# A change to a kernel

A Trainium2 kernel in Tile. Each change is traced through the code before it is run; then its result is given, and at the end why.

## The inputs

The reference program's inputs, by name, type and shape:

~~~text
x: float32 [8, 8, 256, 256]
L0_conv_fc0_w: float32 [4, 10, 4]
L0_conv_fc0_b: float32 [40]
L0_conv_w_w: float32 [4, 4, 10, 10]
L0_conv_w_b: float32 [4, 40]
L0_conv_sp_w1: float32 [4, 4, 10, 10, 12, 12, 2]
L0_conv_sp_w2: float32 [4, 4, 10, 10, 12, 12, 2]
L0_conv_betas: float32 [4, 4]
L0_conv_fc1_w: float32 [4, 128, 10]
L0_conv_fc1_b: float32 [512]
L0_conv_fc2_w: float32 [4, 2, 128]
L0_conv_fc2_b: float32 [8]
~~~

## The kernel

This version passes the check below. Lines that stand in the diff are not repeated here, as marked.

~~~python
from contextlib import ExitStack
import numpy as np
import concourse.bass as bass
import concourse.tile as tile
from concourse import mybir
from concourse.masks import make_identity
from concourse._compat import with_exitstack
F32 = mybir.dt.float32
AF = mybir.ActivationFunctionType
ALU = mybir.AluOpType
AX = mybir.AxisListType
PSUM = bass.MemoryType.PSUM
NB = 8
C = 8
HW = 256
NPIX = HW * HW
G = 4
WID = 10
NM = 12
HID = 128
EPS = 1e-5
# ... lines 22 to 79 stand in the diff
    def softplus(t, n, name):
        e = const.tile([128, n], F32, tag=f"{name}_e", name=f"{name}_e")
        nc.vector.tensor_scalar(e, t, -1.0, None, ALU.mult)
        nc.vector.tensor_tensor(e, e, t, ALU.max)
        nc.scalar.activation(e, e, AF.Exp, scale=-1.0)
        nc.vector.tensor_scalar(e, e, 1.0, None, ALU.add)
        nc.scalar.activation(e, e, AF.Ln)
        sp = const.tile([128, n], F32, tag=f"{name}_sp", name=f"{name}_sp")
        nc.vector.tensor_scalar(sp, t, 0.0, None, ALU.max)
        nc.vector.tensor_tensor(sp, sp, e, ALU.add)
        nc.vector.tensor_scalar(sp, sp, 1e-20, None, ALU.max)
        rs = const.tile([128, n], F32, tag=f"{name}_rs", name=f"{name}_rs")
        nc.vector.tensor_scalar(rs, sp, 1.1, None, ALU.mult)
# ... lines 93 to 111 stand in the diff
            nc.vector.bn_stats(st[:, i, :], c)
        mv = sb.tile([128, 2], F32, tag="mv", name=f"mv_{name}")
        nc.vector.bn_aggr(mv, st.rearrange("p n s -> p (n s)"))
        p = ps_a(f"p_st_{name}")
        mm(p[:, 0:1], grp, mv[:, 0:1], start=True, stop=True)
        mr = sb.tile([128, 2], F32, tag="mr", name=f"mr_{name}")
        nc.vector.tensor_copy(mr[:, 0:1], p[:, 0:1])
# ... lines 119 to 151 stand in the diff
                        xn[:, r + i // 2, 128 * (i % 2) : 128 * (i % 2 + 1)], ident,
                    )
                nc.vector.tensor_copy(
                    xt[:, :, r : r + 2, :], t.rearrange("p (r f c) -> p f r c", r=2, f=2)
                )
            for i in range(2):
                p = ps_a(f"p_a0_{b}_{half}_{i}")
                for f in range(2):
                    mm(p[:32, :], fw[:, f, :], xt[:, f, 4 * i : 4 * i + 4, :],
                       start=f == 0, stop=f == 1)
                r0 = 8 * half + 4 * i
                nc.vector.tensor_copy(
# ... lines 164 to 170 stand in the diff
                a0[:32, 8 * i : 8 * (i + 1), :].rearrange("p c r -> p (c r)"), ident[:32, :32],
# ... lines 172 to 195 stand in the diff
            )
        nc.vector.tensor_reduce(
# ... lines 198 to 237 stand in the diff
        return bt
# ... lines 239 to 260 stand in the diff
        nc.vector.tensor_tensor(f[:, 0], s[0][:, :, :, 0, :], s[1][:, :, :, 1, :], ALU.subtract)
        nc.vector.tensor_tensor(f[:, 1], s[0][:, :, :, 1, :], s[1][:, :, :, 0, :], ALU.add)
        for q in range(4):
            pq = slice(32 * q, 32 * q + 32)
            for z, slot, part, sign in ((0, 0, 0, 1.0), (0, 1, 1, 1.0), (1, 0, 1, -1.0), (1, 1, 0, 1.0)):
                k0 = 12 * slot + 3 * q
                dst = fz[z][pq, :, :, k0 : k0 + 3].rearrange("p o g k -> p k g o")
                if z == 0:
                    nc.vector.tensor_copy(dst, f[pq, part])
# ... lines 270 to 379 stand in the diff
            return act
        def second(rb, act, acc):
            for g in range(G):
# ... lines 383 to 398 stand in the diff
                        second(*late)
                        if late[0] == 15:
                            residual(t - 1, late[2])
                    late = (rb, act, acc)
            if t == 4:
                between()
        second(*late)
        residual(7, late[2])
        return x1
    def dilate(b, x1):
        mr = group_stats([x1[:, 1 + r, 1 : HW + 1] for r in range(16)], f"y{b}")
        for lo, hi in ((1, 113), (113, 128)):
            nc.sync.dma_start(x1[lo:hi, 0, 1 : HW + 1], x1[lo - 1 : hi - 1, 16, 1 : HW + 1])
            nc.sync.dma_start(x1[lo - 1 : hi - 1, 17, 1 : HW + 1], x1[lo:hi, 1, 1 : HW + 1])
        nc.vector.tensor_scalar(x1[:, 0, :], x1[:, 0, :], edge[:, 0:1], None, ALU.min)
# ... lines 414 to 420 stand in the diff
            nc.vector.tensor_tensor(o, m[:, 0:4], m[:, 1:5], ALU.max)
            nc.vector.tensor_tensor(o, o, m[:, 2:6], ALU.max)
            nc.vector.tensor_scalar(o, o, mr[:, 0:1], mr[:, 1:2], ALU.subtract, ALU.mult)
            nc.vector.tensor_scalar(o[:, :, 0:1], o[:, :, 0:1], PAD, None, ALU.max)
            nc.vector.tensor_scalar(o[:, :, HW - 1 : HW], o[:, :, HW - 1 : HW], PAD, None, ALU.max)
            if r == 0:
                nc.vector.tensor_scalar(o[:, 0, :], o[:, 0, :], edge[:, 2:3], None, ALU.max)
            if r == 12:
                nc.vector.tensor_scalar(o[:, 3, :], o[:, 3, :], edge[:, 3:4], None, ALU.max)
# ... lines 430 to 482 stand in the diff
        f = np.fft.fft2(v.astype(np.float64))[kx][:, :NM].reshape(2 * NM, 4, 3).transpose(1, 0, 2)
        xe[:, : 2 * NM, 0, :, :, 2 + j] = f.real[..., None]
# ... lines 485 to 527 stand in the diff
    }
def kernel(**inputs):
    import concourse.bacc as bacc
    from concourse.bass_utils import run_bass_kernel_spmd as run
    given = {k.replace("L0_conv_", ""): np.asarray(v) for k, v in inputs.items()}
    arrays = {f"in_{k}": np.ascontiguousarray(v) for k, v in {**_tables(), **_layout(**given)}.items()}
    n_img = given["x"].shape[0]
    nc = bacc.Bacc("TRN2", target_bir_lowering=False, num_devices=1)
    aps = {
        k[3:]: nc.dram_tensor(k, v.shape, mybir.dt.from_np(v.dtype), kind="ExternalInput").ap()
        for k, v in arrays.items()
    }
    out = nc.dram_tensor("out", (n_img, C, NPIX), F32, kind="ExternalOutput").ap()
    with tile.TileContext(nc) as tc:
        fno_dilate_kernel(tc, aps, out)
    r = run(nc, [arrays], core_ids=[0])
    return r.results[0]["out"].reshape(n_img, C, HW, HW)
~~~

## The check

Each version is built for the chip and then run in the instruction-level simulator with its race detector on. The run must end, and the outputs must be finite and agree with the reference within bounds. A version can fail by a data race, a semaphore race, a deadlock, NaN or inf, wrong values, a read of memory that it has not written, or a refusal by the build. The simulator fills memory that was never written with NaN and refuses most reads of bytes that still belong to an earlier tile. Tile gives a tile its slot at its first write; tiles of one tag take their slots in the order in which the code first writes them, while other ready work may be reordered; a deadlock over slots is found when the kernel is built.

## Change 1, to the kernel above

~~~diff
--- before.py
+++ after.py
@@ -22,58 +22,63 @@
 PAD = -2.0
 BIG = 3.0e38
 NBLK = 3
-BR = 86
-START = (0, 85, 170)
-CH = 4
-DR = 8
+NCH = 11
+NQ = 4
+CS = 2 * NCH
+PIX = 2 * HW
 @with_exitstack
 def fno_dilate_kernel(ctx: ExitStack, tc: tile.TileContext, a: dict, out: bass.AP):
     nc = tc.nc
     mm = nc.tensor.matmul
+    PE = mybir.EngineType.PE
     const = ctx.enter_context(tc.tile_pool(name="const", bufs=1))
     sb = ctx.enter_context(tc.tile_pool(name="sb", bufs=2))
-    ps = ctx.enter_context(tc.tile_pool(name="ps", bufs=2, space=PSUM))
+    ps = ctx.enter_context(tc.tile_pool(name="ps", bufs=4, space=PSUM))
     def ps_z(name):
-        return ps.tile([128, 2, 512], F32, tag="z", bufs=3, name=name)
+        return ps.tile([128, 2, 512], F32, tag="z", name=name)
     def ps_a(name):
-        return ps.tile([128, 512], F32, tag="a", bufs=2, name=name)
-    ps_t = ps_a
+        return ps_z(name)[:, 0, :]
+    def part(i):
+        return slice(32 * i, 32 * i + 32)
     def load(name, shape):
         t = const.tile(list(shape), F32, tag=f"c_{name}", name=f"c_{name}")
         nc.sync.dma_start(t, a[name])
         return t
     def load_x(b):
-        t = sb.tile([128, 4096], F32, tag="x", name=f"x_{b}")
+        t = sb.tile([128, 4096], F32, tag="x", bufs=1, name=f"x_{b}")
         nc.sync.dma_start(t, a["x"][b].rearrange("c (p f) -> (c p) f", p=16))
         return t
     x_tiles = {0: load_x(0)}
     ident = const.tile([128, 128], F32, tag="ident", name="ident")
     make_identity(nc, ident)
     grp = load("grp", (128, 128))
-    grpx = load("grpx", (128, 24))
     fw = load("fw", (128, 2, 32))
+    fw8 = load("fw8", (128, 8, 32))
     eh0 = load("eh0", (128, 3, 2, 32))
     xe = load("xe", (128, 6, G, 5))
     wext = const.tile([128, G, WID, 5], F32, tag="c_wext", name="c_wext")
     nc.sync.dma_start(wext.rearrange("p g o j -> p (g o j)"), a["wext"].partition_broadcast(128))
-    cosg = load("cosg", (128, NBLK * BR))
-    sing = load("sing", (128, NBLK * BR))
-    binv = load("binv", (128, HW))
-    eh = load("eh", (BR, 3, NBLK, 32))
+    cosg = load("cosg", (128, NBLK * NQ * CS))
+    sing = load("sing", (128, NBLK * NQ * CS))
+    binv = load("binv", (128, 4, HW))
+    eh_f = load("eh_f", (NQ * CS, 3, NBLK, 32))
+    eh_q = load("eh_q", (128, 3, NBLK, 32))
     beta_p = load("beta_p", (128, 4))
     beta_a = const.tile([128, 4 * G], F32, tag="c_beta_a", name="c_beta_a")
     nc.sync.dma_start(beta_a, a["beta"].partition_broadcast(128))
-    bias = load("bias", (128, 4))
-    fc0 = load("fc0", (128, 29))
-    wt = load("wt", (128, 4, 128))
+    bias3 = load("bias3", (128, 1))
+    fc0x = load("fc0x", (128, 6))
+    fc0c = load("fc0c", (128, 3))
+    wbd = load("wbd", (128, WID, G))
+    wbias = load("wbias", (1, 4, WID, G))
+    wt = load("wt", (128, 4, G, 32))
     w1 = load("w1", (128, NBLK, HID))
     w2 = load("w2", (128, G, 47))
     b2 = load("b2", (128, 1))
     edge = load("edge", (128, 4))
-    h = const.tile([128, BR * HW], F32, tag="h", name="h")
-    gz = [const.tile([128, CH, 128], F32, tag=f"gz{i}", name=f"gz{i}") for i in range(2)]
-    for t in gz:
-        nc.gpsimd.memset(t, 0.0)
+    h = const.tile([128, NCH, NQ, PIX], F32, tag="h", name="h")
+    for c in range(NCH):
+        nc.gpsimd.memset(h[:, c], 0.0)
     fz = [const.tile([128, WID, G, 32], F32, tag=f"fz{i}", name=f"fz{i}") for i in range(2)]
     for t in fz:
         nc.gpsimd.memset(t, 0.0)
@@ -93,19 +98,44 @@
         nc.vector.reciprocal(rs, rs)
         return sp, rs
     sp_p, rs_p = softplus(beta_p, 4, "bp")
-    _, rs_a = softplus(beta_a, 4 * G, "ba")
-    spb = const.tile([128, 4], F32, tag="spb", name="spb")
-    nc.vector.tensor_tensor(spb, sp_p, bias, ALU.mult)
-    for l in range(1, 4):
-        nc.vector.tensor_scalar(wt[:, l, :], wt[:, l, :], rs_p[:, l - 1 : l], None, ALU.mult)
+    sp_a, rs_a = softplus(beta_a, 4 * G, "ba")
+    io = const.tile([128, 4 * G], F32, tag="io", name="io")
+    nc.vector.tensor_copy(io[:, 0:4], sp_a[:, 0:4])
+    nc.vector.tensor_tensor(io[:, 4:12], sp_a[:, 4:12], rs_a[:, 0:8], ALU.mult)
+    nc.vector.tensor_copy(io[:, 12:16], rs_a[:, 8:12])
     nc.vector.tensor_scalar(w1, w1, sp_p[:, 3:4], None, ALU.mult)
     for g in range(G):
         nc.vector.tensor_scalar(w2[:, g, :], w2[:, g, :], rs_a[:, 12 + g : 13 + g], None, ALU.mult)
-    wc = const.tile([32, 128], F32, tag="wc", name="wc")
-    p = ps_a("p_wc")
-    mm(p[:29, :128], fc0, wt[:, 0, :], start=True, stop=True)
-    nc.vector.tensor_copy(wc[:29, :], p[:29, :128])
-    def group_stats(chunks, name, want_x=False):
+    wc = const.tile([128, 32], F32, tag="wc", name="wc")
+    p = ps_z("p_wc")
+    for g in range(G):
+        mm(p[32 * g : 32 * g + 6, 0, :32], fc0x[part(g), :], wt[part(g), 0, g, :], start=True, stop=True)
+    mm(p[:3, 1, : WID * G], fc0c, wbd.rearrange("p o g -> p (o g)"), start=True, stop=True)
+    nc.gpsimd.memset(wc, 0.0)
+    for g in range(G):
+        gs = slice(32 * g, 32 * g + 6)
+        nc.vector.tensor_scalar(wc[gs, :], p[gs, 0, :32], sp_p[gs, 0:1], None, ALU.mult)
+    cv = const.tile([3, WID, G], F32, tag="cv", name="cv")
+    nc.vector.tensor_tensor(
+        cv, p[:3, 1, : WID * G].rearrange("p (o g) -> p o g", o=WID),
+        sp_a[:3, 0:4].unsqueeze(1).to_broadcast([3, WID, G]), ALU.mult,
+    )
+    for l in range(3):
+        nc.vector.tensor_tensor(
+            fz[0][0:1, :, :, 24 + l], wbias[:, l],
+            sp_a[0:1, 4 * l : 4 * l + 4].unsqueeze(1).to_broadcast([1, WID, G]), ALU.mult,
+        )
+    nc.vector.tensor_tensor(fz[0][0:1, :, :, 24], fz[0][0:1, :, :, 24], cv[0:1], ALU.add)
+    nc.sync.dma_start(fz[0][24:25, :, :, 24], cv[1:2])
+    nc.sync.dma_start(fz[0][0:1, :, :, 28], cv[2:3])
+    nc.vector.tensor_tensor(
+        wt, wt, io.rearrange("p (l g) -> p l g", l=4).unsqueeze(3).to_broadcast([128, 4, G, 32]), ALU.mult,
+    )
+    nc.vector.tensor_tensor(
+        wext.rearrange("p g o j -> p g (o j)"), wext.rearrange("p g o j -> p g (o j)"),
+        io[:, 0:4].unsqueeze(2).to_broadcast([128, G, 5 * WID]), ALU.mult,
+    )
+    def group_stats(chunks, name):
         n = len(chunks)
         st = sb.tile([128, n, 6], F32, tag="bn", name=f"bn_{name}")
         for i, c in enumerate(chunks):
@@ -119,33 +149,23 @@
         d = sb.tile([128, 1], F32, tag="d", name=f"d_{name}")
         nc.vector.tensor_tensor(d, mv[:, 0:1], mr[:, 0:1], ALU.subtract)
         nc.vector.scalar_tensor_tensor(mv[:, 1:2], d, d, mv[:, 1:2], ALU.mult, ALU.add)
-        def finish(dst, lhs, m):
-            q = ps_a(f"p_sv_{name}_{m}")
-            mm(q[:m, 0:1], lhs, mv[:, 0:1], start=True, stop=True)
-            mm(q[:m, 1:2], lhs, mv[:, 1:2], start=True, stop=True)
-            nc.vector.tensor_copy(dst[:m, 0:1], q[:m, 0:1])
-            nc.vector.tensor_scalar(dst[:m, 1:2], q[:m, 1:2], EPS, None, ALU.add)
-            nc.scalar.activation(dst[:m, 1:2], dst[:m, 1:2], AF.Sqrt)
-            nc.vector.reciprocal(dst[:m, 1:2], dst[:m, 1:2])
-        finish(mr, grp, 128)
-        if not want_x:
-            return mr
-        mx = sb.tile([32, 2], F32, tag="mx", name=f"mx_{name}")
-        finish(mx, grpx, 24)
-        return mr, mx
+        q = ps_a(f"p_sv_{name}")
+        mm(q[:, 0:1], grp, mv[:, 1:2], start=True, stop=True)
+        nc.vector.tensor_scalar(mr[:, 1:2], q[:, 0:1], EPS, None, ALU.add)
+        nc.scalar.activation(mr[:, 1:2], mr[:, 1:2], AF.Sqrt)
+        nc.vector.reciprocal(mr[:, 1:2], mr[:, 1:2])
+        return mr
     def spectrum_x(b):
         x = x_tiles[b]
-        mr, mx = group_stats([x[:, 512 * i : 512 * (i + 1)] for i in range(8)], f"x{b}", True)
+        mr = group_stats([x[:, 512 * i : 512 * (i + 1)] for i in range(8)], f"x{b}")
         a0 = sb.tile([128, 128, 16], F32, tag="A", bufs=1, name=f"a0_{b}")
         for half in range(2):
-            xn = sb.tile([128, 8, HW], F32, tag="w", name=f"xn_{b}_{half}")
-            nc.vector.tensor_scalar(
-                xn.rearrange("p r w -> p (r w)"), x[:, 2048 * half : 2048 * (half + 1)],
-                mr[:, 0:1], mr[:, 1:2], ALU.subtract, ALU.mult,
-            )
-            xt = sb.tile([128, 2, 8, 128], F32, tag="w", name=f"xt_{b}_{half}")
+            xn = x[:, 2048 * half : 2048 * (half + 1)]
+            nc.vector.tensor_scalar(xn, xn, mr[:, 0:1], mr[:, 1:2], ALU.subtract, ALU.mult)
+            xn = xn.rearrange("p (r w) -> p r w", r=8)
+            xt = sb.tile([128, 2, 8, 128], F32, tag="ht", name=f"xt_{b}_{half}")
             for r in range(0, 8, 2):
-                t = ps_t(f"p_xt_{b}_{half}_{r}")
+                t = ps_a(f"p_xt_{b}_{half}_{r}")
                 for i in range(4):
                     nc.tensor.transpose(
                         t[:, 128 * i : 128 * (i + 1)],
@@ -164,7 +184,7 @@
                     a0[:32, :, r0 : r0 + 4], p[:32, :].rearrange("p (r c) -> p c r", r=4)
                 )
         x2 = sb.tile([128, C, 2, 32], F32, tag="xs", name=f"x2_{b}")
-        t = ps_t(f"p_x2_{b}")
+        t = ps_a(f"p_x2_{b}")
         for i in range(16):
             nc.tensor.transpose(
                 t[:, 32 * i : 32 * (i + 1)],
@@ -172,24 +192,21 @@
             )
         nc.vector.tensor_copy(x2.rearrange("p c f k -> p (c f k)"), t)
         p = ps_a(f"p_xs_{b}")
-        for q in range(4):
-            for part in range(2):
-                n = 0
-                for term in range(2):
-                    for f in range(2):
-                        mm(p[32 * q : 32 * q + 32, 24 * part : 24 * part + 24],
-                           eh0[:, spectrum_table(part, term), f, :],
-                           x2[:, :, f, 12 * term + 3 * q : 12 * term + 3 * q + 3],
-                           start=n == 0, stop=n == 3)
-                        n += 1
+        for k in range(2):
+            for n in range(4):
+                term, f = n // 2, n % 2
+                for q in range(4):
+                    mm(p[part(q), 24 * k : 24 * k + 24], eh0[:, spectrum_table(k, term), f, :],
+                       x2[:, :, f, 12 * term + 3 * q : 12 * term + 3 * q + 3],
+                       start=n == 0, stop=n == 3)
         xe4 = xe.rearrange("p (s k) g j -> p s g j k", s=2)
-        for part in range(2):
+        for k in range(2):
             nc.vector.tensor_copy(
-                xe4[:, part, :, 0:2, :],
-                p[:, 24 * part : 24 * part + 24].rearrange("p (g j k) -> p g j k", g=G, j=2),
+                xe4[:, k, :, 0:2, :],
+                p[:, 24 * k : 24 * k + 24].rearrange("p (g j k) -> p g j k", g=G, j=2),
             )
         bt = sb.tile([128, 2, 3, G, WID], F32, tag="B", bufs=1, name=f"B_{b}_0")
-        prod = sb.tile([128, 6, G, WID, 5], F32, tag="w", name=f"prod_{b}")
+        prod = sb.tile([128, 6, G, WID, 5], F32, tag="ht", name=f"prod_{b}")
         for i in range(6):
             nc.vector.tensor_tensor(
                 prod[:, i], wext, xe[:, i].unsqueeze(2).to_broadcast([128, G, WID, 5]), ALU.mult
@@ -198,40 +215,50 @@
             bt.rearrange("p s k g o -> p (s k g o)"),
             prod.rearrange("p i g o j -> p (i g o) j"), AX.X, ALU.add,
         )
-        return bt, mx
-    def spectrum_table(part, term):
-        return 0 if part == term else (1 if part == 0 else 2)
-    def spectrum_h(b, l, at_w):
-        rows = sb.tile([128, NBLK * WID, G, 32], F32, tag="big", bufs=1, name=f"AT_{b}_{l}")
-        for j0 in range(0, NBLK * WID, 4):
-            n = min(4, NBLK * WID - j0)
-            t = ps_t(f"p_at_{b}_{l}_{j0}")
-            for i in range(n):
-                nc.tensor.transpose(t[:BR, 128 * i : 128 * (i + 1)], at_w[:, :, j0 + i], ident)
-            dst = rows[:BR, j0 : j0 + n].rearrange("p j g k -> p (j g k)")
-            if (j0 // 4) % 2 == 0:
-                nc.vector.tensor_copy(dst, t[:BR, : 128 * n])
-            else:
-                nc.scalar.copy(dst, t[:BR, : 128 * n])
+        return bt, mr
+    def spectrum_table(k, term):
+        return 0 if k == term else (1 if k == 0 else 2)
+    def spectrum_h(b, l, at):
+        rows = sb.tile([128, NBLK * WID * 128], F32, tag="big", bufs=1, name=f"AT_{b}_{l}")
+        if l % 2 == 1:
+            view = rows.rearrange("p (i g k) -> p i g k", g=G, k=32)
+            for j0 in range(0, NBLK * WID, 8):
+                n = min(8, NBLK * WID - j0)
+                t = ps_z(f"p_at_{b}_{l}_{j0}")
+                for i in range(n):
+                    nc.tensor.transpose(
+                        t[: NQ * CS, i // 4, 128 * (i % 4) : 128 * (i % 4 + 1)],
+                        at[:, :, :, j0 + i], ident)
+                dst = rows[: NQ * CS, 128 * j0 : 128 * (j0 + n)]
+                src = t[: NQ * CS].rearrange("p u w -> p (u w)")[:, : 128 * n]
+                if (j0 // 8) % 2 == 0:
+                    nc.vector.tensor_copy(dst, src)
+                else:
+                    nc.scalar.copy(dst, src)
+            eh, m = eh_f, NQ * CS
+            read = lambda blk, k0: view[:m, WID * blk : WID * (blk + 1), :, k0 : k0 + 3]
+        else:
+            view = rows.rearrange("p (g i k) -> p i g k", g=G, k=32)
+            for i in range(4):
+                cut = at[:, NBLK * WID * i : NBLK * WID * (i + 1), :]
+                over = bass.AP(cut.tensor, cut.offset, [cut.ap[0], cut.ap[1], [1, 32]])
+                nc.vector.transpose(rows[:, 960 * i : 960 * (i + 1)].rearrange("p (i r) -> p i r", r=32), over)
+            eh, m = eh_q, 128
+            read = lambda blk, k0: view[:m, WID * blk : WID * (blk + 1), :, k0 : k0 + 3]
         p = ps_a(f"p_b_{b}_{l}")
-        for q in range(4):
-            for part in range(2):
-                n = 0
-                for term in range(2):
-                    for blk in range(NBLK):
-                        k0 = 12 * term + 3 * q
-                        mm(p[32 * q : 32 * q + 32, 120 * part : 120 * part + 120],
-                           eh[:, spectrum_table(part, term), blk, :],
-                           rows[:BR, WID * blk : WID * (blk + 1), :, k0 : k0 + 3],
-                           start=n == 0, stop=n == 2 * NBLK - 1)
-                        n += 1
+        for k in range(2):
+            for n in range(2 * NBLK):
+                term, blk = n // NBLK, n % NBLK
+                for q in range(4):
+                    mm(p[part(q), 120 * k : 120 * k + 120], eh[:, spectrum_table(k, term), blk, :],
+                       read(blk, 12 * term + 3 * q), start=n == 0, stop=n == 2 * NBLK - 1)
         bt = sb.tile([128, 2, 3, G, WID], F32, tag="B", bufs=1, name=f"B_{b}_{l}")
-        s = rs_a[:, 4 * (l - 1) : 4 * l]
-        for part in range(2):
+        s = io[:, 4 * l : 4 * l + 4]
+        for part_ in range(2):
             for k in range(3):
                 nc.vector.tensor_tensor(
-                    bt[:, part, k].rearrange("p g i -> p i g"),
-                    p[:, 120 * part : 120 * part + 120].rearrange(
+                    bt[:, part_, k].rearrange("p g i -> p i g"),
+                    p[:, 120 * part_ : 120 * part_ + 120].rearrange(
                         "p (i g k) -> p i g k", i=WID, g=G)[:, :, :, k],
                     s.unsqueeze(1).to_broadcast([128, WID, G]), ALU.mult,
                 )
@@ -239,22 +266,22 @@
     def load_sw(b, l):
         tiles = []
         for k in range(3):
-            t = sb.tile([128, G, 2 * WID, WID], F32, tag="sw", name=f"sw_{b}_{l}_{k}")
+            t = sb.tile([128, G, 2 * WID, WID], F32, tag="xs", name=f"sw_{b}_{l}_{k}")
             nc.sync.dma_start(t.rearrange("p g m i -> p (g m i)"), a["spw"][l, k])
             tiles.append(t)
         return tiles
     def mix(b, l, bt):
-        s = [sb.tile([128, 3, G, 2, WID], F32, tag="xs", name=f"S{i}_{b}_{l}") for i in range(2)]
+        s = [sb.tile([128, 3, G, 2, WID], F32, tag=f"S{i}", bufs=1, name=f"S{i}_{b}_{l}") for i in range(2)]
         sw = load_sw(b, l)
         for k in range(3):
-            for part in range(2):
-                pr = sb.tile([128, G, 2 * WID, WID], F32, tag="w", name=f"pr_{b}_{l}_{k}_{part}")
+            for k2 in range(2):
+                pr = sb.tile([128, G, 2 * WID, WID], F32, tag="ht", name=f"pr_{b}_{l}_{k}_{k2}")
                 nc.vector.tensor_tensor(
-                    pr, sw[k], bt[:, part, k].unsqueeze(2).to_broadcast([128, G, 2 * WID, WID]),
+                    pr, sw[k], bt[:, k2, k].unsqueeze(2).to_broadcast([128, G, 2 * WID, WID]),
                     ALU.mult,
                 )
                 nc.vector.tensor_reduce(
-                    s[part][:, k].rearrange("p g s o -> p (g s o)"),
+                    s[k2][:, k].rearrange("p g s o -> p (g s o)"),
                     pr.rearrange("p g m i -> p (g m) i"), AX.X, ALU.add,
                 )
         f = sb.tile([128, 2, 3, G, WID], F32, tag="F", bufs=1, name=f"F_{b}_{l}")
@@ -270,110 +297,127 @@
                 else:
                     nc.scalar.activation(dst, f[pq, part], AF.Copy, scale=sign)
     def rows_of(b, l):
-        gt = sb.tile([128, BR, 32], F32, tag="big", bufs=1, name=f"G_{b}_{l}")
+        even = l % 2 == 0
+        gt = sb.tile([128, NQ * CS, 32], F32, tag="big" if even else "A", bufs=1, name=f"G_{b}_{l}")
         nc.gpsimd.memset(gt[:, :, NBLK * WID :], 0.0)
         gv = gt[:, :, : NBLK * WID].rearrange("p r (n o) -> p o n r", n=NBLK)
+        m = NBLK * NQ * CS
         for o in range(0, WID, 2):
             p = ps_z(f"p_g_{b}_{l}_{o}")
             for u in range(2):
-                q = p[:, u, : NBLK * BR]
+                q = p[:, u, :m]
                 mm(q, fz[0][:, o + u].rearrange("p g k -> p (g k)"), cosg, start=True, stop=False)
                 mm(q, fz[1][:, o + u].rearrange("p g k -> p (g k)"), sing, start=False, stop=True)
-            src = p[:, :, : NBLK * BR].rearrange("p u (n r) -> p u n r", n=NBLK)
+            src = p[:, :, :m].rearrange("p u (n r) -> p u n r", n=NBLK)
             if (o // 2) % 2 == 0:
                 nc.vector.tensor_copy(gv[:, o : o + 2], src)
             else:
                 nc.scalar.copy(gv[:, o : o + 2], src)
-        return gt
-    def layer(b, l, gt, mx=None):
-        at_w = None
-        if l < 3:
-            at_w = sb.tile([128, BR, 32], F32, tag="A", bufs=1, name=f"A_{b}_{l}")
+        gt = gt.rearrange("p (f r) o -> p f r o", f=NQ)
+        if even:
+            return gt
+        z = sb.tile([128, NQ, CS, 32], F32, tag="big", bufs=1, name=f"Z_{b}_{l}")
+        for g in range(G):
+            for j in range(NQ):
+                nc.sync.dma_start(z[part(j), g], gt[part(g), j])
+        return z
+    def layer(b, l, z, mr=None):
+        at = None
+        if l == 1:
+            at = sb.tile([128, G * NBLK * WID + 1, 24], F32, tag="A", bufs=1, name=f"A_{b}_{l}")
+            nc.gpsimd.memset(at[:, :, CS:], 0.0)
+            nc.gpsimd.memset(at[:, G * NBLK * WID], 0.0)
+        elif l < 3:
+            at = sb.tile([128, NQ, CS, 32], F32, tag="A", bufs=1, name=f"A_{b}_{l}")
         ht = {}
-        def transform(r0, n):
-            for r in range(r0, r0 + n, 2):
-                if r % DR == 0:
-                    ht[0] = sb.tile([128, 2, DR, 128], F32, tag="w", name=f"ht_{b}_{l}_{r}")
-                t = ps_t(f"p_ht_{b}_{l}_{r}")
-                for i in range(4):
-                    c0 = (r + i // 2) * HW + 128 * (i % 2)
-                    nc.tensor.transpose(t[:, 128 * i : 128 * (i + 1)], h[:, c0 : c0 + 128], ident)
-                s = r % DR
-                nc.vector.tensor_copy(
-                    ht[0][:, :, s : s + 2, :], t.rearrange("p (r f c) -> p f r c", r=2, f=2)
-                )
-            r1 = r0 + n
-            if r1 % DR == 0 or r1 == BR:
-                m = DR if r1 % DR == 0 else BR % DR
-                p = ps_a(f"p_aw_{b}_{l}_{r1}")
-                for f in range(2):
-                    for g in range(G):
-                        gs = slice(32 * g, 32 * g + 32)
-                        mm(p[gs, : 32 * m], fw[:, f, :], ht[0][:, f, :m, gs],
-                           start=f == 0, stop=f == 1)
-                nc.vector.tensor_copy(
-                    at_w[:, r1 - m : r1, :].rearrange("p r c -> p (r c)"), p[:, : 32 * m]
-                )
-        lag = None
-        for k, r0 in enumerate(range(0, BR, CH)):
-            n = min(CH, BR - r0)
-            if l == 0:
-                xs = sb.tile([32, CH * HW], F32, tag="xs", name=f"xs_{b}_{k}")
-                for blk in range(NBLK):
-                    c0 = (START[blk] + r0) * HW
+        def turn(c):
+            if c % 2 == 0:
+                ht[0] = sb.tile([128, 2, NQ, 2, 8, 32], F32, tag="ht", name=f"ht_{b}_{l}_{c}")
+            nc.vector.transpose(
+                ht[0][:, c % 2].rearrange("p f s v i -> p (f s v i)"),
+                h[:, c].rearrange("p f w -> p (f w)"),
+            )
+            return (ht[0], c // 2, 2) if c % 2 == 1 else ((ht[0], c // 2, 1) if c == NCH - 1 else None)
+        def transform(t, d, n):
+            m = 2 * n * NBLK * WID
+            pair = [ps_z(f"p_d_{b}_{l}_{d}_{i}") for i in range(2)]
+            for v in range(8):
+                for f in range(NQ):
+                    for q in range(NQ):
+                        mm(pair[q // 2][part(f), q % 2, :m], fw8[part(q), v, :],
+                           t[part(q), :n, f, :, v, : NBLK * WID], start=v == 0, stop=v == 7)
+            for i in range(2):
+                src = pair[i][:, :, :m]
+                if l == 1:
+                    dst = at[:, : G * NBLK * WID].rearrange("p (q i) r -> p q i r", q=NQ)[
+                        :, 2 * i : 2 * i + 2, :, 4 * d : 4 * d + 2 * n]
+                    src = src.rearrange("p q (r i) -> p q i r", i=NBLK * WID)
+                else:
+                    dst = at[:, 2 * i : 2 * i + 2, 4 * d : 4 * d + 2 * n, : NBLK * WID]
+                    src = src.rearrange("p q (r i) -> p q r i", i=NBLK * WID)
+                if i == 0:
+                    nc.vector.tensor_copy(dst, src)
+                else:
+                    nc.scalar.copy(dst, src)
+        if l == 0:
+            for c in range(NCH):
+                for g in range(G):
                     nc.sync.dma_start(
-                        xs[8 * blk : 8 * blk + 8, : n * HW], a["x"][b][:, c0 : c0 + n * HW]
-                    )
-                nc.sync.dma_start(xs[24:29, : n * HW], a["grid"][:, r0 * HW : (r0 + n) * HW])
-                nc.vector.tensor_scalar(
-                    xs[:24, : n * HW], xs[:24, : n * HW], mx[:24, 0:1], mx[:24, 1:2],
-                    ALU.subtract, ALU.mult,
-                )
-            z = gz[k % 2]
-            for g in range(G):
-                gs = slice(32 * g, 32 * g + 32)
-                nc.gpsimd.tensor_copy(z[gs, :n, gs], gt[gs, r0 : r0 + n, :])
-            p = ps_z(f"p_z_{b}_{l}_{k}")
-            for i in range(n // 2):
-                c0 = 2 * i * HW
-                if l == 0:
-                    mm(p[:, i, :], wc[:29, :], xs[:29, c0 : c0 + 2 * HW], start=True, stop=False)
-                else:
-                    mm(p[:, i, :], wt[:, l, :], h[:, r0 * HW + c0 : r0 * HW + c0 + 2 * HW],
-                       start=True, stop=False)
-                for r in range(2):
-                    mm(p[:, i, HW * r : HW * (r + 1)], z[:, 2 * i + r, :], binv,
-                       start=False, stop=r == 1)
-            dst = h[:, r0 * HW : (r0 + n) * HW]
-            src = p[:, : n // 2, :].rearrange("p i w -> p (i w)")
+                        h[32 * g : 32 * g + 6, c].rearrange("p f w -> p (f w)"), a["xp"][b, c, g])
+                hc = h[:, c].rearrange("p f w -> p (f w)")
+                nc.vector.tensor_scalar(hc, hc, mr[:, 0:1], mr[:, 1:2], ALU.subtract, ALU.mult)
+        ready = []
+        with tc.manual_schedule(engines={PE}):
+            for c in range(NCH):
+                pair = [ps_z(f"p_z_{b}_{l}_{c}_{i}") for i in range(2)]
+                for f in range(NQ):
+                    for q in range(NQ):
+                        o = pair[q // 2][part(f), q % 2, :]
+                        if l == 0:
+                            k = slice(32 * q, 32 * q + 6)
+                            mm(o, wc[k, :], h[k, c, f, :], start=True, stop=False)
+                        else:
+                            g = q if l % 2 == 0 else f
+                            mm(o, wt[part(q), l, g, :], h[part(q), c, f, :], start=True, stop=False)
+                for s in range(2):
+                    for f in range(NQ):
+                        for q in range(NQ):
+                            mm(pair[q // 2][part(f), q % 2, HW * s : HW * (s + 1)],
+                               z[part(q), f, 2 * c + s, :], binv[part(q), l, :],
+                               start=False, stop=s == 1)
+                for i in range(2):
+                    dst = h[:, c, 2 * i : 2 * i + 2, :]
+                    if l < 3:
+                        nc.scalar.activation(dst, pair[i], AF.Silu)
+                    elif i == 0:
+                        nc.vector.tensor_scalar(dst, pair[i], bias3, None, ALU.add)
+                    else:
+                        nc.scalar.activation(dst, pair[i], AF.Identity, bias=bias3)
+                if l < 3:
+                    ready.append(turn(c))
+                    if c >= 2 and ready[c - 2] is not None:
+                        transform(*ready[c - 2])
             if l < 3:
-                nc.scalar.activation(dst, src, AF.Silu, bias=spb[:, l : l + 1], scale=sp_p[:, l : l + 1])
-                if lag is not None:
-                    transform(*lag)
-                lag = (r0, n)
-            elif k % 2 == 0:
-                nc.vector.tensor_scalar(dst, src, bias[:, 3:4], None, ALU.add)
-            else:
-                nc.scalar.activation(dst, src, AF.Identity, bias=bias[:, 3:4])
-        if l < 3:
-            transform(*lag)
-        return at_w
+                for r in ready[-2:]:
+                    if r is not None:
+                        transform(*r)
+        return at
     def head(b, between):
-        x = x_tiles[b]
         x1 = sb.tile([128, 18, HW + 2], F32, tag="big", bufs=1, name=f"x1_{b}")
         nc.gpsimd.memset(x1[:, 0:1, :], -BIG)
         nc.gpsimd.memset(x1[:, 17:18, :], -BIG)
         nc.gpsimd.memset(x1[:, 1:17, 0:1], -BIG)
         nc.gpsimd.memset(x1[:, 1:17, HW + 1 : HW + 2], -BIG)
+        nc.sync.dma_start(
+            x1[:, 1:17, 1 : HW + 1], a["x"][b].rearrange("c (p r w) -> (c p) r w", p=16, r=16))
         def first(t, rb):
-            row = 16 * rb + 2 * t
-            blk = 0 if row + 1 < START[0] + BR else (1 if row + 1 < START[1] + BR else 2)
-            c0 = (row - START[blk]) * HW
-            act = sb.tile([128, G, 512], F32, tag="w", name=f"act_{b}_{t}_{rb}")
+            n = 16 * t + rb
+            c, blk, j = n // 12, n % 12 // 4, n % 4
+            act = sb.tile([128, G, 512], F32, tag="ht", name=f"act_{b}_{t}_{rb}")
             pair = [ps_z(f"p_fc1_{b}_{t}_{rb}_{i}") for i in range(2)]
             for g in range(G):
                 gs = slice(32 * g, 32 * g + 32)
-                mm(pair[g // 2][:, g % 2, :], w1[gs, blk, :], h[gs, c0 : c0 + 512],
+                mm(pair[g // 2][:, g % 2, :], w1[gs, blk, :], h[gs, c, j, :],
                    start=True, stop=True)
             for i in range(2):
                 nc.scalar.activation(act[:, 2 * i : 2 * i + 2, :], pair[i], AF.Silu)
@@ -383,16 +427,14 @@
                 mm(acc[32 * g : 32 * g + 32, :], w2[:, g, 15 - rb : 47 - rb], act[:, g, :],
                    start=rb == 0, stop=rb == 15)
         def residual(t, acc):
+            y = x1[:, 1 + 2 * t : 3 + 2 * t, 1 : HW + 1]
             nc.vector.scalar_tensor_tensor(
-                x1[:, 1 + 2 * t : 3 + 2 * t, 1 : HW + 1],
-                acc.rearrange("p (r w) -> p r w", r=2), b2,
-                x[:, 512 * t : 512 * (t + 1)].rearrange("p (r w) -> p r w", r=2),
-                ALU.add, ALU.add,
+                y, acc.rearrange("p (r w) -> p r w", r=2), b2, y, ALU.add, ALU.add,
             )
         late = None
         for t in range(8):
             acc = ps_a(f"p_fc2_{b}_{t}")
-            with tc.manual_schedule(engines={mybir.EngineType.PE}):
+            with tc.manual_schedule(engines={PE}):
                 for rb in range(16):
                     act = first(t, rb)
                     if late is not None:
@@ -414,7 +456,7 @@
         nc.vector.tensor_scalar(x1[:, 17, :], x1[:, 17, :], edge[:, 1:2], None, ALU.min)
         y = out[b].rearrange("c (p f) -> (c p) f", p=16)
         for r in range(0, 16, 4):
-            m = sb.tile([128, 6, HW], F32, tag="w", name=f"m_{b}_{r}")
+            m = sb.tile([128, 6, HW], F32, tag="ht", name=f"m_{b}_{r}")
             nc.vector.tensor_tensor(m, x1[:, r : r + 6, 0:HW], x1[:, r : r + 6, 1 : HW + 1], ALU.max)
             nc.vector.tensor_tensor(m, m, x1[:, r : r + 6, 2 : HW + 2], ALU.max)
             o = sb.tile([128, 4, HW], F32, tag="xs", name=f"o_{b}_{r}")
@@ -430,53 +472,63 @@
             nc.vector.tensor_tensor(o, o, x1[:, 1 + r : 5 + r, 1 : HW + 1], ALU.add)
             nc.sync.dma_start(y[:, HW * r : HW * (r + 4)], o.rearrange("p r w -> p (r w)"))
     def prologue(b):
-        bt, mx = spectrum_x(b)
+        bt, mr = spectrum_x(b)
         mix(b, 0, bt)
-        return mx
+        return mr
     n_img = a["x"].shape[0]
-    mx = {0: prologue(0)}
+    mr = {0: prologue(0)}
     for b in range(n_img):
         if b + 1 < n_img:
             x_tiles[b + 1] = load_x(b + 1)
-        at_w = layer(b, 0, rows_of(b, 0), mx[b])
+        at_w = layer(b, 0, rows_of(b, 0), mr[b])
         for l in range(1, 4):
             mix(b, l, spectrum_h(b, l, at_w))
             at_w = layer(b, l, rows_of(b, l))
         def between():
             if b + 1 < n_img:
-                mx[b + 1] = prologue(b + 1)
+                mr[b + 1] = prologue(b + 1)
         x1 = head(b, between)
         dilate(b, x1)
 def _angle(n):
     return 2.0 * np.pi * (np.asarray(n, np.int64) % HW) / HW
+def _row_of():
+    rows = np.full((NBLK, NQ, NCH, 2), -1)
+    for n in range(HW // 2):
+        c, blk, j = n // 12, n % 12 // 4, n % 4
+        rows[blk, j, c] = 16 * (n % 16) + 2 * (n // 16) + np.arange(2)
+    return rows
 def _tables():
     f32 = np.float32
     w, ky = np.arange(HW), np.arange(NM)
     kx = np.concatenate([np.arange(NM), np.arange(HW - NM, HW)])
+    row_of = _row_of()
+    real = row_of >= 0
     fw = np.zeros((HW, 32))
     fw[:, :NM] = np.cos(_angle(np.outer(w, ky)))
     fw[:, NM : 2 * NM] = -np.sin(_angle(np.outer(w, ky)))
+    fw8 = np.tile(fw.reshape(8, 32, 32).transpose(1, 0, 2), (4, 1, 1))
     fw = fw.reshape(2, 128, 32).transpose(1, 0, 2)
     rows = np.zeros((3, HW, 32))
     rows[0, :, : 2 * NM] = np.cos(_angle(np.outer(w, kx)))
     rows[1, :, : 2 * NM] = np.sin(_angle(np.outer(w, kx)))
     rows[2] = -rows[1]
     eh0 = rows.reshape(3, 2, 128, 32).transpose(2, 0, 1, 3)
-    eh = np.stack([rows[:, s : s + BR] for s in START], 2).transpose(1, 0, 2, 3).copy()
-    eh[0, :, 1:] = 0.0
-    cosg, sing = np.zeros((4, 32, NBLK, BR)), np.zeros((4, 32, NBLK, BR))
-    for n, s in enumerate(START):
-        ang = _angle(np.outer(kx, s + np.arange(BR)))
-        cosg[:, : 2 * NM, n], sing[:, : 2 * NM, n] = np.cos(ang), np.sin(ang)
-    binv = np.zeros((G, 32, HW))
+    eh = np.where(real[None, ..., None], rows[:, row_of], 0.0).reshape(3, NBLK, NQ, CS, 32)
+    eh = eh.transpose(2, 3, 0, 1, 4)
+    eh_q = np.zeros((NQ, 32, 3, NBLK, 32))
+    eh_q[:, :CS] = eh
+    line = np.linspace(0.0, 1.0, HW).astype(f32)
+    cosg, sing = np.zeros((4, 32) + row_of.shape), np.zeros((4, 32) + row_of.shape)
+    ang = _angle(kx[:, None, None, None, None] * row_of)
+    cosg[:, : 2 * NM], sing[:, : 2 * NM] = np.where(real, np.cos(ang), 0.0), np.where(real, np.sin(ang), 0.0)
+    cosg[0, 2 * NM] = np.where(real, line[row_of], 0.0)
+    binv = np.zeros((4, 32, 4, HW))
     c = np.where(ky == 0, 1.0, 2.0)[:, None] / NPIX
-    binv[:, :NM] = c * np.cos(_angle(np.outer(ky, w)))
-    binv[:, NM : 2 * NM] = -c * np.sin(_angle(np.outer(ky, w)))
-    line = np.linspace(0.0, 1.0, HW).astype(f32)
-    grid = np.zeros((5, BR, HW))
-    for n, s in enumerate(START):
-        grid[n] = line[s : s + BR, None]
-    grid[3], grid[4] = line, 1.0
+    binv[:, :NM] = (c * np.cos(_angle(np.outer(ky, w))))[None, :, None]
+    binv[:, NM : 2 * NM] = (-c * np.sin(_angle(np.outer(ky, w))))[None, :, None]
+    for l in range(3):
+        binv[:, 2 * NM + l, l] = 1.0
+    binv[:, 2 * NM + 4, 0] = line
     planes = [np.broadcast_to(line[:, None], (HW, HW)), np.broadcast_to(line, (HW, HW)), np.ones((HW, HW))]
     xe = np.zeros((4, 32, 2, 3, G, 5))
     for j, v in enumerate(planes):
@@ -485,43 +537,52 @@
         xe[:, : 2 * NM, 1, :, :, 2 + j] = f.imag[..., None]
     p = np.arange(128)
     grp = (p[:, None] // 32 == p // 32) / 32.0
-    grpx = (p[:, None] // 32 == (np.arange(24) % 8) // 2) / 32.0
     edge = np.zeros((128, 4))
     top, bottom = p % 16 == 0, p % 16 == 15
     edge[:, 0], edge[:, 1] = np.where(top, -BIG, BIG), np.where(bottom, -BIG, BIG)
     edge[:, 2], edge[:, 3] = np.where(top, PAD, -BIG), np.where(bottom, PAD, -BIG)
     tables = {
-        "fw": fw, "eh0": eh0, "eh": eh, "cosg": cosg.reshape(128, -1), "sing": sing.reshape(128, -1),
-        "binv": binv.reshape(128, HW), "grid": grid.reshape(5, -1), "xe": xe.reshape(128, 6, G, 5),
-        "grp": grp, "grpx": grpx, "edge": edge,
+        "fw": fw, "fw8": fw8, "eh0": eh0, "eh_f": eh.reshape(NQ * CS, 3, NBLK, 32),
+        "eh_q": eh_q.reshape(128, 3, NBLK, 32), "cosg": cosg.reshape(128, -1),
+        "sing": sing.reshape(128, -1), "binv": binv.reshape(128, 4, HW),
+        "xe": xe.reshape(128, 6, G, 5), "grp": grp, "edge": edge,
     }
     return {k: np.ascontiguousarray(v, f32) for k, v in tables.items()}
 def _layout(x, fc0_w, fc0_b, w_w, w_b, sp_w1, sp_w2, betas, fc1_w, fc1_b, fc2_w, fc2_b):
     z = lambda *s: np.zeros(s, np.float32)
-    fc0, wt, bias, beta_p = z(128, 29), z(128, 4, 128), z(128, 4), z(128, 4)
+    fc0x, fc0c, wbd, wt = z(128, 6), z(128, 3), z(128, WID, G), z(128, 4, G, 32)
+    bias3, beta_p, wbias = z(128, 1), z(128, 4), z(1, 4, WID, G)
     w1, w2, b2 = z(128, NBLK, HID), z(HID, G, 47), z(128, 1)
+    wbias[0] = w_b.reshape(4, G, WID).transpose(0, 2, 1)
     for g in range(G):
         beta_p[32 * g : 32 * g + 32] = betas[:, g]
-        bias[32 * g + 30, 3] = 1.0
+        bias3[32 * g + 30] = 1.0
         w1[32 * g + 30] = fc1_b[HID * g : HID * (g + 1)]
+        s = slice(32 * g, 32 * g + WID)
+        fc0c[s, 0], fc0c[s, 1], fc0c[s, 2] = fc0_b[WID * g : WID * (g + 1)], fc0_w[g, :, 2], fc0_w[g, :, 3]
+        wbd[s, :, g] = w_w[0, g].T
         for blk in range(NBLK):
+            o = slice(WID * blk, WID * (blk + 1))
             s = slice(32 * g + WID * blk, 32 * g + WID * (blk + 1))
-            fc0[s, 8 * blk + 2 * g : 8 * blk + 2 * g + 2] = fc0_w[g, :, 0:2]
-            fc0[s, 24 + blk] = fc0_w[g, :, 2]
-            fc0[s, 27] = fc0_w[g, :, 3]
-            fc0[s, 28] = fc0_b[WID * g : WID * (g + 1)]
-            wt[s, :, s] = w_w[:, g].transpose(2, 0, 1)
-            bias[s] = w_b[:, WID * g : WID * (g + 1)].T
+            fc0x[s, 2 * blk : 2 * blk + 2] = fc0_w[g, :, 0:2]
+            bias3[s, 0] = w_b[3, WID * g : WID * (g + 1)]
             w1[s, blk] = fc1_w[g].T
+            for q in range(NQ):
+                wt[32 * q + WID * blk : 32 * q + WID * (blk + 1), :, g, o] = w_w[:, g].transpose(2, 0, 1)
         w2[:, g, 15], w2[:, g, 31] = fc2_w[g, 0], fc2_w[g, 1]
     b2[:, 0] = np.repeat(fc2_b, 16)
     spw = z(4, 3, 4, 32, G, 2, WID, WID)
     for n, w in enumerate((sp_w1, sp_w2)):
         v = w.reshape(4, G, WID, WID, NM, 4, 3, 2).transpose(0, 6, 5, 4, 1, 7, 3, 2)
         spw[:, :, :, NM * n : NM * (n + 1)] = v
+    rows = np.where(_row_of() < 0, 0, _row_of()).transpose(2, 0, 1, 3)
+    xp = x.reshape(-1, G, 2, HW, HW)[:, :, :, rows]
+    xp = xp.transpose(0, 3, 1, 4, 2, 5, 6, 7)
     return {
         "x": np.ascontiguousarray(x).reshape(x.shape[0], C, NPIX),
-        "fc0": fc0, "wt": wt, "bias": bias, "beta_p": beta_p, "w1": w1, "w2": w2, "b2": b2,
+        "xp": np.ascontiguousarray(xp).reshape(x.shape[0], NCH, G, 6, NQ * PIX),
+        "fc0x": fc0x, "fc0c": fc0c, "wbd": wbd, "wbias": wbias, "wt": wt, "bias3": bias3,
+        "beta_p": beta_p, "w1": w1, "w2": w2, "b2": b2,
         "beta": np.ascontiguousarray(betas).reshape(1, 16),
         "wext": np.concatenate([fc0_w, fc0_b.reshape(G, WID, 1)], 2).reshape(1, 200),
         "spw": spw.reshape(4, 3, 128, -1),
~~~

### Trace

**Step 1, the hunks in order.**
- Constants: `NCH`, `NQ`, `CS`=22 and `PIX`=512 replace the overlapped blocks.
- PSUM: tag "z" has four two-bank slots, and `ps_a` returns half of one.
- "x" drops to one buffer, there are new tables, and `h` becomes `[128, 11, 4, 512]`, memset to zero.
- The softplus scale moves into `wt`, `wext`, `wc` and `io`; the biases of layers 0 to 2 move into columns 24 to 26 of `fz[0]`.
- `group_stats` loses `want_x`; `spectrum_x` normalises `x` in place.
- `spectrum_h` splits by parity of `l`; `rows_of` uses tags "A" and "big" and, for odd `l`, DMAs into `z`.
- `layer`: 32×32 array tiles, `turn` is new, `transform` is rewritten, and `at` has another shape for l=1.
- `head` loads the image into `x1`; tables and layout follow.

**Step 2, PSUM space.** A "z" tile is 2·512·4 = 4096 bytes, or two banks. Four slots make 8 banks, exactly the size of PSUM. In `layer` a `pair` takes two slots and a `transform` pair takes two; each is emptied by copies that need no further slot. In `head`, `acc` holds one slot and a `pair` two, leaving one. No cycle appears.

**Step 3, SBUF bytes.** The large items are `h` 90112, "ht" 2·16384 = 32768, "big" 18·258·4 = 18576, "xs" 2·4096 = 8192, "x" 16384 and "A" 121·24·4 = 11616. They sum to 177648.

Constants and small working tiles: `cosg` and `sing` 2112, `binv` 4096, `eh_f` and `eh_q` 2304, `fz` 10240, `wt` 2048, `w1` 1536, `w2` 752, `xe` 480, `wext` 800, `fw` and `fw8` 1280, `eh0` 768, `ident` and `grp` 1024, S, B and F 3840. These make 31280. The rest (`wbias` 640, `bn` 768, `wbd`, `wc`, `cv` and scalars) comes to about 2700.

The total is near 211600, under the about 208 KiB which the Trainium skill's SBUF page leaves usable. The margin is narrow, but it fits.

**Step 4, tags "big" and "A" over layers.** For l=0, G is in "big" and `at` in "A". For l=1, AT is in "big", G in "A" after the transposes of `at`, Z in "big" after AT's matmuls, and the new `at` in "A" after the DMAs from G. For l=2, AT then G are in "big". For l=3 the order repeats that of l=1, and `x1` follows in "big". Each first write waits only on earlier work.

**Step 5, does column 24 of `fz` survive `mix`?** `dst = fz[z][pq, :, :, k0 : k0 + 3]` has k0 at most 12+9 = 21, so columns 0 to 23 are rewritten. Columns 24 to 28 keep their values. `cosg` is 1 at partition 0 for real rows, and `binv[:, 2 * NM + l, l] = 1.0` selects the bias of its own layer. This closes.

**Step 6, layout through the layers.** At l=0, partition block q is the group and slot f is the image part. The output goes to `pair[q // 2][part(f), q % 2, :]`, so partition and slot swap. At l=1 `g = f` follows, with `z[part(j), g]` in the matching order. At l=3 the result has groups on partitions again, as `h[gs, c, j, :]` in `first` reads.

**Step 7, row tiles sharing a bank.** In `layer` and `transform`, row tile q writes bank q of its pair, so no bank is shared. In `p_wc`, `mm(p[32 * g : 32 * g + 6, 0, :32], ...)` puts four row tiles in one bank, each in its own quadrant. The Trainium skill's PSUM page quotes AWS that different row tiles may not access one bank at once, while the collision it measured was within one quadrant. This remains a possible conflict, not a certain one.

**Step 8, `transform` for l=0.** With n=2, m = 2·2·30 = 120, and `src = pair[i][:, :, :m]` is [128, 2, 120]. The matmul's moving operand `t[part(q), :n, f, :, v, : NBLK * WID]` runs over n, row and channel, so the columns are ordered (r, i). `dst = at[:, 2 * i : 2 * i + 2, 4 * d : 4 * d + 2 * n, : NBLK * WID]` is [128, 2, 4, 30], and the source view "p q r i" is [128, 2, 4, 30]. They agree. The last trip, d=5 and n=1, gives 2×2×30 on both sides, ending at row 22.

**Step 9, `transform` for l=1.** Here `dst` is `"p (q i) r -> p q i r"` sliced `[:, 2 * i : 2 * i + 2, :, 4 * d : 4 * d + 2 * n]`. For d=0 that is [128, 2, 30, 4]. The source is `src.rearrange("p q (r i) -> p q i r", i=NBLK * WID)`, which is [128, 2, 30, 4]. The last two axes agree: 30 and 4.

Does any later line swap them? No: next come `nc.vector.tensor_copy(dst, src)` and `nc.scalar.copy(dst, src)`. The middle trip d=2 has the same 30×4 on both sides, and d=5 has 30×2 on both. The element counts agree (240 and 120), and so do the shapes.

**Step 10, what the mismatch does.** A builder that compares operand shapes would refuse a copy whose axes disagree. One that only counts elements pairs them in order: destination (i=0, r=1) receives source (i=0, r=1). Had the orders differed, channels and rows of `at` would be scrambled, and `spectrum_h` for l=2 would contract wrong data, giving finite wrong values.

The printed elementwise copies take care to match shapes: `x2.rearrange("p c f k -> p (c f k)")` against flat `t`, and the removed `src = p[:, : n // 2, :].rearrange("p i w -> p (i w)")` against flat `h`. That points to a shape check, though no printed line states one.

**Step 11, the overlapping read.** `over` reads 32 elements at stride 24. The last start is 119·24 = 2856, ending at 2888 of 2904, and row 120 and columns 22 and 23 are memset. `eh_q` is zero for rows 22 to 31. No unwritten bytes are read.

**Step 12, weighing.** The copies of step 10 remain the main worry, so the version is likely not to pass. A build refusal over unequal operand shapes would come before anything runs and ranks first. Without that check, unequal orders would give wrong values from layer 2 on. The `p_wc` bank sharing ranks behind both.

Verdict before the run: the build refuses it (chance of passing: 4 in 100).

### Result

The version passed the check. It also gave the right result on a Trainium2 chip.

## Why change 1 passed

A near version deadlocked:

~~~text
DeadlockException: Deadlock detected!
Tile x_2_7724 (needed by I-7725, InstDMACopy from kernel.py::49) is waiting for a slot of tag 'x' of pool 'sb' (bufs=1); all of that tag's slots are held by x_1_392.
Tile G_1_0_7726 (needed by I-7727, InstMemset from kernel.py::304) is waiting for a slot of tag 'big' of pool 'sb' (bufs=1); all of that tag's slots are held by x1_0_5729.
Tile xt_1_0_6821 (needed by I-6827, InstTensorCopy from kernel.py::176) is waiting for a slot of tag 'ht' of pool 'sb' (bufs=2); all of that tag's slots are held by act_0_4_15_6781, xn_1_0_6819.
[cut]
~~~

From that version to this one:

~~~diff
--- before.py
+++ after.py
@@ -161,9 +161,7 @@
         a0 = sb.tile([128, 128, 16], F32, tag="A", bufs=1, name=f"a0_{b}")
         for half in range(2):
-            xn = sb.tile([128, 8, HW], F32, tag="ht", name=f"xn_{b}_{half}")
-            nc.vector.tensor_scalar(
-                xn.rearrange("p r w -> p (r w)"), x[:, 2048 * half : 2048 * (half + 1)],
-                mr[:, 0:1], mr[:, 1:2], ALU.subtract, ALU.mult,
-            )
+            xn = x[:, 2048 * half : 2048 * (half + 1)]
+            nc.vector.tensor_scalar(xn, xn, mr[:, 0:1], mr[:, 1:2], ALU.subtract, ALU.mult)
+            xn = xn.rearrange("p (r w) -> p r w", r=8)
             xt = sb.tile([128, 2, 8, 128], F32, tag="ht", name=f"xt_{b}_{half}")
             for r in range(0, 8, 2):
~~~

The easiest break was slots of tag "ht", which has two. `between()` runs after t = 4, when `late` still holds `act_0_4_15`. Its reader `second(*late)` is coded only after the prologue and after the next `first`, and `manual_schedule(engines={PE})` keeps its matmuls behind those of that `first`, whose own "z" tiles are written after the prologue's in tag order.

The near version took that slot with `xn = sb.tile([128, 8, HW], F32, tag="ht", ...)`. The message names both holders, `act_0_4_15_6781` and `xn_1_0_6819`, while `xt_1_0_6821` waits. `xn` is likely stuck too: three `p_xt` tiles beside the accumulator fill the four "z" slots, and their copies wait for `xt`. The waits on "x" and "big" look like consequences.

Here `xn = x[:, 2048 * half : 2048 * (half + 1)]` normalises in place, so `xt`, `prod` and `pr` can take the free slot in turn. Overwriting is safe: `group_stats` has read `x`, `head` loads the raw image into `x1` by its own DMA, and `layer` reads `a["xp"]`. The rule, tiles of one tag first written in code order, is the stated Tile rule.

The trace in hindsight. Steps 10 and 12 went wrong, since the views of step 9 agree. Step 9 quoted its line rightly: as printed, `src = src.rearrange("p q (r i) -> p q i r", i=NBLK * WID)` stands in the branch for l = 1, so there both views are `[128, 2, 30, 4]`. Step 10 inferred a shape check from style, and step 12 expected a failure; the build accepted the copies, the check passed and the chip's result was right. The printed lines show that the views are equal.

No step traced the slots of "ht"; step 3 only counted its bytes. Step 2 checked only PSUM, and step 4 only "big" and "A". The position of `between()` before the pending `second(*late)` and the two buffers of "ht" were printed and decide the real risk. Step 2 also omitted the accumulator kept across the prologue. Step 7's conflict did not appear in either run, though that alone does not prove it impossible.

To carry over. When a prologue is inserted inside a software-pipelined loop, count the slots of each shared tag that the pending iteration still holds, and check that the inserted code can finish with the rest.
